# DLRM tower: embedding gathers, feature-interaction layers and a three-layer dense network

A Trainium2 kernel in raw Bass, and a series of changes to it. Each change is traced through the code, then its result is given.

The kernel scores 512 samples of 24 features with 16 values each, as one hand-synchronised program per engine. GpSimd gathers embedding rows into `emb` for tiles of 128 samples, the vector engine splits them into three bfloat16 parts in `xs`, and the tensor engine works through eight units of 64 samples. In `unit`, the matmuls of unit `u` are interleaved over twelve steps with `back` for unit `u - 1` and `front` for unit `u + 1`; the scalar engine moves most results from PSUM to SBUF, and the vector engine forms the products in `prod`. Eight PSUM banks are in use, and `misc` is shared in turn by transposes, join sums and Gram sums. Order between engines comes only from semaphores that count up, waited on with `wait_ge`.

## The inputs

The reference program's inputs, by name, type and shape:

~~~text
dense_ctx: float32 [512, 16]
ids: int32 [512, 24]
tbl_0: float32 [125000, 16]
tbl_1: float32 [1000, 16]
tbl_2: float32 [125000, 16]
tbl_3: float32 [1000, 16]
tbl_4: float32 [125000, 16]
tbl_5: float32 [1000, 16]
tbl_6: float32 [12500, 16]
tbl_7: float32 [1000, 16]
tbl_8: float32 [1250, 16]
tbl_9: float32 [125000, 16]
tbl_10: float32 [1000, 16]
tbl_11: float32 [1000, 16]
tbl_12: float32 [12500, 16]
tbl_13: float32 [1250, 16]
tbl_14: float32 [1000, 16]
tbl_15: float32 [1000, 16]
tbl_16: float32 [1250, 16]
tbl_17: float32 [1000, 16]
tbl_18: float32 [125000, 16]
tbl_19: float32 [12500, 16]
tbl_20: float32 [125000, 16]
tbl_21: float32 [1000, 16]
tbl_22: float32 [1250, 16]
tbl_23: float32 [125000, 16]
W_top1: float32 [208, 512]
b_top1: float32 [512]
W_top2: float32 [512, 256]
b_top2: float32 [256]
W_top3: float32 [256, 1]
L0_rec_W0: float32 [576, 64]
L0_rec_W1: float32 [1536, 64]
L0_rec_W2: float32 [1536, 64]
~~~

## The kernel

This version passes the check below.

~~~python
import concourse.bass as bass
from concourse import mybir
from contextlib import ExitStack
import numpy as np
F32 = mybir.dt.float32
BF16 = mybir.dt.bfloat16
I32 = mybir.dt.int32
ALU = mybir.AluOpType
ACT = mybir.ActivationFunctionType
AX = mybir.AxisListType
B, F, D, H = 512, 24, 16, 64
PARTS = 3
XP = PARTS * F
TILE_B = 128
TILES = B // TILE_B
UNIT_B = 64
UNITS = B // UNIT_B
GB = 8
GROUPS = UNIT_B // GB
CG = GROUPS // 2
CHUNK = CG * GB * D
FH = F // 2
PAIRS = F * (F + 1) // 2
PT = 3
PR = PAIRS // PT
W0K = 6
W0R = F * F // W0K
GF = (FH + 1) * GB
D_CTX, N1, N2 = 16, 512, 256
C_PAIR, C_SPREAD, C_JOIN, C_EYE = 0, PAIRS, PAIRS + FH * 128, PAIRS + FH * 128 + F
C_BF = C_EYE + 128
C_F32 = 128 + GB
def dlrm_tower(nc, a, out):
    ctx = ExitStack()
    with ctx:
        def sb(name, shape, dt=F32):
            return ctx.enter_context(nc.sbuf_tensor(name, shape, dt))
        def ps(name):
            return ctx.enter_context(nc.psum_tensor(name, [128, 512], F32))
        def sem(name):
            return ctx.enter_context(nc.semaphore(name))
        ids = sb("ids_sb", [128, TILES, F], I32)
        emb = sb("emb", [128, TILES, F * D])
        cbf = sb("cbf", [128, C_BF], BF16)
        cf = sb("cf", [128, C_F32])
        fold = sb("fold", [W0R, W0K, PAIRS])
        w0 = sb("w0", [W0R, W0K, H])
        w0p = sb("w0p", [PR, PT, H])
        w1 = sb("w1", [128, FH, H])
        w2 = sb("w2", [128, FH, H])
        wt1a = sb("wt1a", [128, N1])
        wt1b = sb("wt1b", [H + D_CTX, N1])
        wt2 = sb("wt2", [128, N1 // 128, N2])
        wt3 = sb("wt3", [128, N2 // 128])
        b1 = sb("b1", [128, N1 // 128])
        b2 = sb("b2", [128, N2 // 128])
        rest1 = sb("rest1", [128, F * D])
        xs = sb("xs", [128, D, XP], BF16)
        xt = sb("xt", [XP, 2, GROUPS * 128], BF16)
        xdiag = sb("xdiag", [128, 2, GROUPS, F + 1, GB])
        sq = sb("sq", [PR, PT, 2, CHUNK])
        x1 = sb("x1", [128, 2, 2, CHUNK])
        prod = sb("prod", [128, 3, 2, CHUNK])
        x2 = sb("x2", [128, CHUNK])
        x2t = sb("x2t", [128, CG, 128])
        gram = sb("gram", [128, UNITS * FH * UNIT_B])
        z12 = sb("z12", [128, B])
        z3d = sb("z3d", [H + D_CTX, B])
        h1 = sb("h1", [128, N1 // 128, B])
        h2 = sb("h2", [128, N2 // 128, B])
        y = sb("y", [1, B])
        spread_ps = [ps(f"spread{i}") for i in range(4)]
        x2_ps, x1_ps, pair_ps, misc = ps("x2_ps"), ps("x1_ps"), ps("pair_ps"), ps("misc")
        misc_bf = misc[:, :].bitcast(BF16)
        ids_in, cbf_in, cf_in, w0_in, w1_in, w2_in = (sem(n) for n in (
            "ids_in", "cbf_in", "cf_in", "w0_in", "w1_in", "w2_in"))
        top_in, ctx_in, ones_in = sem("top_in"), sem("ctx_in"), sem("ones_in")
        gathered = [sem(f"gathered{k}") for k in range(TILES)]
        split_step, split_done = sem("split_step"), sem("split_done")
        w0p_mm, w0p_done = sem("w0p_mm"), sem("w0p_done")
        xt_mm, xt_done = sem("xt_mm"), sem("xt_done")
        join_mm, xdiag_done = sem("join_mm"), sem("xdiag_done")
        pair_mm, sq_done = sem("pair_mm"), sem("sq_done")
        x1_mm, x1_done, z1_done = sem("x1_mm"), sem("x1_done"), sem("z1_done")
        spread_mm, prod_done, x2_mm, x2_done = sem("spread_mm"), sem("prod_done"), sem("x2_mm"), sem("x2_done")
        x2t_mm, x2t_done = sem("x2t_mm"), sem("x2t_done")
        gram_mm, gram_done = sem("gram_mm"), sem("gram_done")
        z3_mm, z3_done = sem("z3_mm"), sem("z3_done")
        h1_mm, h1_act, h1_dve = sem("h1_mm"), sem("h1_act"), sem("h1_dve")
        h2_mm, h2_act, h2_dve = sem("h2_mm"), sem("h2_act"), sem("h2_dve")
        y_mm, y_done, stored = sem("y_mm"), sem("y_done"), sem("stored")
        eye_f = cf[:, 0:128]
        block_mask = cf[:, 128:128 + GB]
        block = ctx.enter_context(nc.Block())
        @block.sync
        def _(sp):
            sp.dma_start(ids[:, :, :], a["ids"].rearrange("(t p) f -> p t f", p=TILE_B)).then_inc(ids_in, 16)
            sp.dma_start(fold[:, :, :], a["const_fold"].rearrange("(k p) n -> p k n", p=W0R)).then_inc(w0_in, 16)
            sp.dma_start(w0[:, :, :], a["L0_rec_W0"].rearrange("(k p) o -> p k o", p=W0R)).then_inc(w0_in, 16)
            sp.dma_start(cf[:, :], a["const_f32"][:, :]).then_inc(cf_in, 16)
            for w, name, got in ((w1, "L0_rec_W1", w1_in), (w2, "L0_rec_W2", w2_in)):
                rows = a[name].rearrange("(q t h) o -> q h t o", q=2, t=FH)
                for q in range(2):
                    sp.dma_start(w[H * q:H * q + H, :, :], rows[q]).then_inc(got, 16)
            sp.wait_ge(y_done, 1)
            sp.dma_start(out.rearrange("b o -> o b"), y[:, :]).then_inc(stored, 16)
            sp.wait_ge(stored, 16)
        @block.gpsimd
        def _(pool):
            for p in range(2):
                if p == 0:
                    pool.wait_ge(cf_in, 16)
                for g in range(GROUPS):
                    nc.gpsimd.tensor_copy(xdiag[:, p, g, F, :], block_mask).then_inc(ones_in, 1)
            pool.wait_ge(ids_in, 16)
            for k in range(TILES):
                for f in range(F):
                    nc.gpsimd.indirect_dma_start(
                        out=emb[:, k, f * D:(f + 1) * D], out_offset=None, in_=a[f"tbl_{f}"][:, :],
                        in_offset=bass.IndirectOffsetOnAxis(ap=ids[:, k, f:f + 1], axis=0),
                    ).then_inc(gathered[k], 16)
        @block.tensor
        def _(pe):
            def pair_sum(i, xt_half):
                k, c = i // 2, i % 2
                nc.tensor.matmul(pair_ps[0:PR, :], cbf[0:XP, C_PAIR + PR * k:C_PAIR + PR * (k + 1)],
                                 xt[:, xt_half, CHUNK * c:CHUNK * (c + 1)], start=True, stop=True).then_inc(pair_mm, 1)
            def spread(v, t, half):
                for c in range(2):
                    nc.tensor.matmul(spread_ps[2 * (t % 2) + c][:, :],
                                     cbf[0:XP, C_SPREAD + 128 * t:C_SPREAD + 128 * (t + 1)],
                                     xt[:, half, CHUNK * c:CHUNK * (c + 1)], start=True, stop=True).then_inc(spread_mm, 1)
            def back(w, half, t, with_front, last_unit=False):
                if t == 0:
                    pe.wait_ge(x2_done, w + 1)
                    pe.wait_ge(xdiag_done, w + 1)
                    if not last_unit:
                        pe.wait_ge(xdiag_done, w + 2)
                    for g in range(CG):
                        last = nc.tensor.transpose(misc[:, 128 * g:128 * (g + 1)], x2[:, 128 * g:128 * (g + 1)], eye_f)
                    last.then_inc(x2t_mm, 1)
                if t in (2, 4):
                    c = (t - 2) // 2
                    pe.wait_ge(x2t_done, w + 1)
                    if c == 0 and with_front:
                        pe.wait_ge(xt_done, w + 3)
                    if c == 1:
                        pe.wait_ge(gram_done, 2 * w + 1)
                    for g in range(CG):
                        for q in range(2):
                            n = (FH + q) * GB
                            last = nc.tensor.matmul(
                                misc[H * q:H * q + H, GF * g:GF * g + n], x2t[:, g, H * c:H * c + H],
                                xdiag[:, half, CG * c + g, FH * q:FH * q + FH + q, :].rearrange("p f b -> p (f b)"),
                                start=True, stop=True)
                    last.then_inc(gram_mm, 1)
            def front(v, half, rows, t, behind):
                if t == 1:
                    if behind:
                        pe.wait_ge(x2t_done, v - 1)
                    elif v > 0:
                        pe.wait_ge(xdiag_done, v)
                    for d in range(D):
                        last = nc.tensor.transpose(misc_bf[0:XP, UNIT_B * d:UNIT_B * (d + 1)], xs[rows:rows + UNIT_B, d, :],
                                                   cbf[rows:rows + UNIT_B, C_EYE + rows:C_EYE + rows + UNIT_B])
                    last.then_inc(xt_mm, 1)
                if t == 2:
                    pe.wait_ge(xt_done, v + 1)
                if 2 <= t <= 7:
                    i = t - 2
                    if i or behind or not isinstance(v, int) or v > 0:
                        pe.wait_ge(sq_done, 6 * v + i)
                    pair_sum(i, half)
                if t == 5:
                    if behind:
                        pe.wait_ge(gram_done, 2 * v - 2)
                    for g in range(GROUPS):
                        last = nc.tensor.matmul(misc[:, F * g:F * (g + 1)], xt[:, half, 128 * g:128 * (g + 1)],
                                                cbf[0:XP, C_JOIN:C_JOIN + F], start=True, stop=True)
                    last.then_inc(join_mm, 1)
                if t in (5, 7, 9):
                    k = (t - 5) // 2
                    pe.wait_ge(sq_done, 6 * v + 2 * k + 2)
                    if k == 0 and not (isinstance(v, int) and v == 0):
                        pe.wait_ge(x1_done, 4 * v)
                    for c in range(2):
                        last = nc.tensor.matmul(x1_ps[H * c:H * c + H, :], w0p[:, k, :], sq[:, k, c, :],
                                                start=(k == 0), stop=(k == PT - 1))
                    if k == PT - 1:
                        last.then_inc(x1_mm, 1)
            def unit(u, half, is_first, is_last):
                for t in range(FH):
                    n = FH * u + t
                    pe.wait_ge(prod_done, 2 * n + 2)
                    if t == FH - 2 and not is_last:
                        pe.wait_ge(xt_done, u + 2)
                    if t < FH - 2:
                        spread(u, t + 2, half)
                    elif not is_last:
                        spread(u + 1, t + 2 - FH, 1 - half)
                    if t == 0 and not is_first:
                        pe.wait_ge(x2_done, u)
                    for c in range(2):
                        last = nc.tensor.matmul(x2_ps[H * c:H * c + H, :], w1[:, t, :], prod[:, t % 3, c, :],
                                                start=(t == 0), stop=(t == FH - 1))
                    last.then_inc(x2_mm, 1)
                    if not is_first:
                        back(u - 1, 1 - half, t, not is_last)
                    if not is_last:
                        if t == 1 and half == 1:
                            pe.wait_ge(split_done, (u + 3) // 2)
                        front(u + 1, 1 - half, UNIT_B * (1 - half), t, not is_first)
            pe.wait_ge(w0_in, 32)
            for k in range(PT):
                for r in range(W0K):
                    last = nc.tensor.matmul(misc[0:PR, H * k:H * (k + 1)], fold[:, r, PR * k:PR * (k + 1)], w0[:, r, :],
                                            start=(r == 0), stop=(r == W0K - 1))
            last.then_inc(w0p_mm, 1)
            pe.wait_ge(cbf_in, 16)
            pe.wait_ge(cf_in, 16)
            pe.wait_ge(ones_in, 2 * GROUPS)
            pe.wait_ge(w0p_done, 1)
            pe.wait_ge(split_done, 1)
            for t in range(10):
                front(0, 0, 0, t, False)
            pe.wait_ge(w1_in, 32)
            for t in range(2):
                spread(0, t, 0)
            for u in range(UNITS):
                unit(u, u % 2, u == 0, u == UNITS - 1)
            for t in range(5):
                back(UNITS - 1, (UNITS - 1) % 2, t, False, True)
            pe.wait_ge(w2_in, 32)
            pe.wait_ge(gram_done, 2 * UNITS)
            pe.wait_ge(x1_done, 4 * UNITS)
            g_all = gram[:, :].rearrange("p (u f b) -> p f u b", f=FH, b=UNIT_B)
            for t in range(FH):
                for s in range(2):
                    last = nc.tensor.matmul(x1_ps[H * s:H * s + H, 0:B // 2], w2[:, t, :],
                                            g_all[:, t, UNITS // 2 * s:UNITS // 2 * (s + 1), :],
                                            start=(t == 0), stop=(t == FH - 1))
            last.then_inc(z3_mm, 1)
            pe.wait_ge(top_in, 16 * 6)
            pe.wait_ge(ctx_in, 32)
            pe.wait_ge(z1_done, UNITS)
            for m in range(N1 // 128):
                nc.tensor.matmul(spread_ps[m][:, :], wt1a[:, 128 * m:128 * (m + 1)], z12[:, :], start=True, stop=False)
            pe.wait_ge(z3_done, 2)
            for m in range(N1 // 128):
                nc.tensor.matmul(spread_ps[m][:, :], wt1b[:, 128 * m:128 * (m + 1)], z3d[:, :], start=False,
                                 stop=True).then_inc(h1_mm, 1)
            h2_ps = (x2_ps, pair_ps)
            for k in range(N1 // 128):
                pe.wait_ge((h1_act, h1_dve)[k % 2], k // 2 + 1)
                for m in range(N2 // 128):
                    last = nc.tensor.matmul(h2_ps[m][:, :], wt2[:, k, 128 * m:128 * (m + 1)], h1[:, k, :],
                                            start=(k == 0), stop=(k == N1 // 128 - 1))
                    if k == N1 // 128 - 1:
                        last.then_inc(h2_mm, 1)
            for k in range(N2 // 128):
                pe.wait_ge((h2_act, h2_dve)[k % 2], 1)
                last = nc.tensor.matmul(misc[0:1, :], wt3[:, k:k + 1], h2[:, k, :], start=(k == 0), stop=(k == N2 // 128 - 1))
            last.then_inc(y_mm, 1)
        @block.scalar
        def _(act):
            act.dma_start(cbf[:, :], a["const_bf16"][:, :]).then_inc(cbf_in, 16)
            act.dma_start(wt1a[:, :], a["W_top1"][0:128, :]).then_inc(top_in, 16)
            act.dma_start(wt1b[0:H, :], a["W_top1"][128:128 + H, :]).then_inc(top_in, 16)
            act.dma_start(wt1b[H:H + D_CTX, :], a["W_top1"][128 + H:, :]).then_inc(top_in, 16)
            act.dma_start(wt2[:, :, :], a["W_top2"].rearrange("(k p) n -> p k n", p=128)).then_inc(top_in, 16)
            act.dma_start(wt3[:, :], a["W_top3"][:, :]).then_inc(top_in, 16)
            act.dma_start(b1[:, :], a["b_top1"][:, :]).then_inc(top_in, 16)
            act.dma_start(b2[:, :], a["b_top2"][:, :]).then_inc(ctx_in, 16)
            act.dma_start(z3d[H:H + D_CTX, :], a["dense_t"][:, :]).then_inc(ctx_in, 16)
            def copy(o, i):
                return nc.scalar.activation(o, i, ACT.Copy)
            def x2_copy(w):
                act.wait_ge(x2_mm, FH * (w + 1))
                copy(x2[:, :], x2_ps[:, :]).then_inc(x2_done, 1)
            def back(w, t):
                if t == 0:
                    act.wait_ge(x2t_mm, w + 1)
                    copy(x2t[:, :, :].rearrange("p g m -> p (g m)"), misc[:, :]).then_inc(x2t_done, 1)
                if t in (2, 4):
                    c = (t - 2) // 2
                    act.wait_ge(gram_mm, 2 * w + c + 1)
                    sums = misc[:, 0:CG * GF].rearrange("p (g f b) -> p g f b", g=CG, b=GB)
                    here = gram[:, bass.ds(w * FH * UNIT_B, FH * UNIT_B)]
                    here = here.rearrange("p (f c g b) -> p c g f b", f=FH, c=2, g=CG)
                    copy(here[:, c], sums[:, :, 0:FH, :])
                    zs = z12[H:2 * H, bass.ds(w * UNIT_B + c * CG * GB, CG * GB)]
                    copy(zs.rearrange("p (g b) -> p g b", g=CG), sums[H:2 * H, :, FH, :]).then_inc(gram_done, 1)
            def front(v, half, t):
                if t == 1:
                    act.wait_ge(xt_mm, v + 1)
                    copy(xt[:, half, :].rearrange("p (g d b) -> p g d b", g=GROUPS, d=D),
                         misc_bf[0:XP, :].rearrange("p (d g b) -> p g d b", d=D, g=GROUPS)).then_inc(xt_done, 1)
                if 2 <= t <= 7:
                    i = t - 2
                    if i == 0 and not (isinstance(v, int) and v == 0):
                        act.wait_ge(x1_mm, v)
                    act.wait_ge(pair_mm, 6 * v + i + 1)
                    nc.scalar.activation(sq[:, i // 2, i % 2, :], pair_ps[0:PR, :], ACT.Square).then_inc(sq_done, 1)
                if t == 9:
                    act.wait_ge(x1_mm, v + 1)
                    for c in range(2):
                        for q in range(2):
                            copy(x1[H * q:H * q + H, half, c, :], x1_ps[H * c:H * c + H, :]).then_inc(x1_done, 1)
            act.wait_ge(w0p_mm, 1)
            copy(w0p[:, :, :].rearrange("p k o -> p (k o)"), misc[0:PR, 0:PT * H]).then_inc(w0p_done, 1)
            for t in range(10):
                front(0, 0, t)
            for u in range(UNITS):
                if u > 0:
                    x2_copy(u - 1)
                for t in range(FH):
                    if u > 0:
                        back(u - 1, t)
                    if u < UNITS - 1:
                        front(u + 1, (u + 1) % 2, t)
            x2_copy(UNITS - 1)
            for t in range(5):
                back(UNITS - 1, t)
            act.wait_ge(z3_mm, 1)
            for s in range(2):
                copy(z3d[0:H, B // 2 * s:B // 2 * (s + 1)], x1_ps[H * s:H * s + H, 0:B // 2]).then_inc(z3_done, 1)
            act.wait_ge(top_in, 16 * 6)
            act.wait_ge(ctx_in, 32)
            for m in (0, 2):
                act.wait_ge(h1_mm, m + 1)
                nc.scalar.activation(h1[:, m, :], spread_ps[m][:, :], ACT.Relu, bias=b1[:, m:m + 1]).then_inc(h1_act, 1)
            act.wait_ge(h2_mm, 1)
            nc.scalar.activation(h2[:, 0, :], x2_ps[:, :], ACT.Relu, bias=b2[:, 0:1]).then_inc(h2_act, 1)
            act.wait_ge(y_mm, 1)
            copy(y[:, :], misc[0:1, :]).then_inc(y_done, 1)
        @block.vector
        def _(dve):
            def split(k, step):
                parts = xs[:, :, :].rearrange("p d (s f) -> p s f d", s=PARTS)
                x = emb[:, k, :].rearrange("p (f d) -> p f d", d=D)
                r = rest1[:, :].rearrange("p (f d) -> p f d", d=D)
                if step == 0:
                    dve.wait_ge(gathered[k], 16 * F)
                    nc.vector.tensor_copy(parts[:, 0], x).then_inc(split_step, 1)
                if step == 1:
                    dve.wait_ge(split_step, 3 * k + 1)
                    nc.vector.tensor_tensor(r, x, parts[:, 0], ALU.subtract).then_inc(split_step, 1)
                if step == 2:
                    dve.wait_ge(split_step, 3 * k + 2)
                    nc.vector.tensor_copy(parts[:, 1], r).then_inc(split_step, 1)
                if step == 3:
                    dve.wait_ge(split_step, 3 * k + 3)
                    nc.vector.tensor_tensor(parts[:, 2], r, parts[:, 1], ALU.subtract).then_inc(split_done, 1)
            def front(v, half, t):
                if t == 7:
                    dve.wait_ge(join_mm, v + 1)
                    shape = [128, GROUPS, F, GB]
                    x = misc[:, 0:GROUPS * F].rearrange("p (g f) -> p g f", g=GROUPS)
                    nc.vector.tensor_tensor(xdiag[:, half, :, 0:F, :], x.unsqueeze(3).broadcast_to(shape),
                                            block_mask.unsqueeze(1).unsqueeze(1).broadcast_to(shape),
                                            ALU.mult).then_inc(xdiag_done, 1)
            def sum_x1(u, half):
                here = z12[0:H, bass.ds(u * UNIT_B, UNIT_B)].rearrange("p (g b) -> p g b", g=GROUPS)
                nc.vector.tensor_reduce(here, x1[0:H, half, :, :].rearrange("p c (g d b) -> p (c g) b d", g=CG, d=D),
                                        AX.X, ALU.add).then_inc(z1_done, 1)
            for s in range(4):
                split(0, s)
            dve.wait_ge(cf_in, 16)
            for t in range(11):
                front(0, 0, t)
            for u in range(UNITS):
                for t in range(FH):
                    n = FH * u + t
                    if t == 0:
                        dve.wait_ge(x1_done, 4 * (u + 1))
                    for c in range(2):
                        dve.wait_ge(spread_mm, 2 * n + c + 1)
                        if n >= 3:
                            dve.wait_ge(x2_mm, n - 2)
                        nc.vector.tensor_tensor(prod[:, t % 3, c, :], spread_ps[2 * (t % 2) + c][:, :],
                                                x1[:, u % 2, c, :], ALU.mult).then_inc(prod_done, 1)
                    if t == 2:
                        sum_x1(u, u % 2)
                    if u < UNITS - 1:
                        front(u + 1, (u + 1) % 2, t)
                    if u % 2 == 0 and u // 2 + 1 < TILES and t >= FH - 4:
                        split(u // 2 + 1, t - (FH - 4))
            for m in (1, 3):
                dve.wait_ge(h1_mm, m + 1)
                nc.vector.tensor_scalar(h1[:, m, :], spread_ps[m][:, :], b1[:, m:m + 1], 0.0, ALU.add,
                                        ALU.max).then_inc(h1_dve, 1)
            dve.wait_ge(ctx_in, 32)
            dve.wait_ge(h2_mm, 2)
            nc.vector.tensor_scalar(h2[:, 1, :], pair_ps[:, :], b2[:, 1:2], 0.0, ALU.add, ALU.max).then_inc(h2_dve, 1)
def constants():
    import ml_dtypes
    pairs = [(i, j) for i in range(F) for j in range(i, F)]
    fold = np.zeros((F * F, PAIRS), np.float32)
    add = np.zeros((F, PAIRS), np.float32)
    for m, (i, j) in enumerate(pairs):
        add[i, m] = add[j, m] = 1
        if i != j:
            fold[i * F + j, m] = fold[j * F + i, m] = 0.5
        else:
            fold[i * F:(i + 1) * F, m] = -0.5
            fold[i::F, m] = -0.5
            fold[i * F + i, m] = 1
    spread = np.zeros((F, FH, 128), np.float32)
    for t in range(FH):
        spread[t, t, 0:H] = spread[t + FH, t, H:] = 1
    const_bf16 = np.zeros((128, C_BF), np.float32)
    const_bf16[0:XP, C_PAIR:C_SPREAD] = np.tile(add, (PARTS, 1))
    const_bf16[0:XP, C_SPREAD:C_JOIN] = np.tile(spread.reshape(F, -1), (PARTS, 1))
    const_bf16[0:XP, C_JOIN:C_EYE] = np.tile(np.eye(F, dtype=np.float32), (PARTS, 1))
    const_bf16[:, C_EYE:] = np.eye(128)
    const_f32 = np.zeros((128, C_F32), np.float32)
    const_f32[:, 0:128] = np.eye(128)
    const_f32[:, 128:] = np.tile(np.eye(GB), (D, 1))
    return fold, const_bf16.astype(ml_dtypes.bfloat16), const_f32
def kernel(**inputs):
    import concourse.bacc as bacc
    from concourse.bass_utils import run_bass_kernel_spmd as run
    nc = bacc.Bacc("TRN2", target_bir_lowering=False, num_devices=1)
    arrays = {n: np.ascontiguousarray(x) for n, x in inputs.items() if n != "dense_ctx"}
    arrays["dense_t"] = np.ascontiguousarray(np.asarray(inputs["dense_ctx"]).T)
    for name in ("W_top3", "b_top1", "b_top2"):
        arrays[name] = np.ascontiguousarray(arrays[name].reshape(-1, 128).T)
    arrays["const_fold"], arrays["const_bf16"], arrays["const_f32"] = constants()
    args = {n: nc.dram_tensor(n, x.shape, mybir.dt.from_np(x.dtype), kind="ExternalInput").ap()
            for n, x in arrays.items()}
    out = nc.dram_tensor("out", (B, 1), F32, kind="ExternalOutput").ap()
    dlrm_tower(nc, args, out)
    r = run(nc, [arrays], core_ids=[0])
    return r.results[0]["out"]
~~~

## The check

Each version is built for the chip and then run in the instruction-level simulator with its race detector on. The run must end, and the outputs must be finite and agree with the reference within bounds. A version can fail by a data race (a PSUM bank conflict among them), a semaphore race, a deadlock, NaN or inf, wrong values, a read of memory that it has not written, or a refusal by the build. The simulator fills memory that was never written with NaN and refuses most reads of bytes that still belong to an earlier tile.

## Change 1, to the kernel above

~~~diff
--- before.py
+++ after.py
@@ -41,6 +41,7 @@
             return ctx.enter_context(nc.semaphore(name))
         ids = sb("ids_sb", [128, TILES, F], I32)
         emb = sb("emb", [128, TILES, F * D])
+        cbf_f32 = sb("cbf_f32", [128, C_BF])
         cbf = sb("cbf", [128, C_BF], BF16)
         cf = sb("cf", [128, C_F32])
         fold = sb("fold", [W0R, W0K, PAIRS])
@@ -72,8 +73,8 @@
         spread_ps = [ps(f"spread{i}") for i in range(4)]
         x2_ps, x1_ps, pair_ps, misc = ps("x2_ps"), ps("x1_ps"), ps("pair_ps"), ps("misc")
         misc_bf = misc[:, :].bitcast(BF16)
-        ids_in, cbf_in, cf_in, w0_in, w1_in, w2_in = (sem(n) for n in (
-            "ids_in", "cbf_in", "cf_in", "w0_in", "w1_in", "w2_in"))
+        ids_in, cbf_in, cbf_done, cf_in, w0_in, w1_in, w2_in = (sem(n) for n in (
+            "ids_in", "cbf_in", "cbf_done", "cf_in", "w0_in", "w1_in", "w2_in"))
         top_in, ctx_in, ones_in = sem("top_in"), sem("ctx_in"), sem("ones_in")
         gathered = [sem(f"gathered{k}") for k in range(TILES)]
         split_step, split_done = sem("split_step"), sem("split_done")
@@ -263,7 +264,7 @@
             last.then_inc(y_mm, 1)
         @block.scalar
         def _(act):
-            act.dma_start(cbf[:, :], a["const_bf16"][:, :]).then_inc(cbf_in, 16)
+            act.dma_start(cbf_f32[:, :], a["const_sel"][:, :]).then_inc(cbf_in, 16)
             act.dma_start(wt1a[:, :], a["W_top1"][0:128, :]).then_inc(top_in, 16)
             act.dma_start(wt1b[0:H, :], a["W_top1"][128:128 + H, :]).then_inc(top_in, 16)
             act.dma_start(wt1b[H:H + D_CTX, :], a["W_top1"][128 + H:, :]).then_inc(top_in, 16)
@@ -363,6 +364,8 @@
                 here = z12[0:H, bass.ds(u * UNIT_B, UNIT_B)].rearrange("p (g b) -> p g b", g=GROUPS)
                 nc.vector.tensor_reduce(here, x1[0:H, half, :, :].rearrange("p c (g d b) -> p (c g) b d", g=CG, d=D),
                                         AX.X, ALU.add).then_inc(z1_done, 1)
+            dve.wait_ge(cbf_in, 16)
+            nc.vector.tensor_copy(cbf[:, :], cbf_f32[:, :]).then_inc(cbf_done, 1)
             for s in range(4):
                 split(0, s)
             dve.wait_ge(cf_in, 16)
@@ -393,7 +396,6 @@
             dve.wait_ge(h2_mm, 2)
             nc.vector.tensor_scalar(h2[:, 1, :], pair_ps[:, :], b2[:, 1:2], 0.0, ALU.add, ALU.max).then_inc(h2_dve, 1)
 def constants():
-    import ml_dtypes
     pairs = [(i, j) for i in range(F) for j in range(i, F)]
     fold = np.zeros((F * F, PAIRS), np.float32)
     add = np.zeros((F, PAIRS), np.float32)
@@ -408,15 +410,15 @@
     spread = np.zeros((F, FH, 128), np.float32)
     for t in range(FH):
         spread[t, t, 0:H] = spread[t + FH, t, H:] = 1
-    const_bf16 = np.zeros((128, C_BF), np.float32)
-    const_bf16[0:XP, C_PAIR:C_SPREAD] = np.tile(add, (PARTS, 1))
-    const_bf16[0:XP, C_SPREAD:C_JOIN] = np.tile(spread.reshape(F, -1), (PARTS, 1))
-    const_bf16[0:XP, C_JOIN:C_EYE] = np.tile(np.eye(F, dtype=np.float32), (PARTS, 1))
-    const_bf16[:, C_EYE:] = np.eye(128)
+    const_sel = np.zeros((128, C_BF), np.float32)
+    const_sel[0:XP, C_PAIR:C_SPREAD] = np.tile(add, (PARTS, 1))
+    const_sel[0:XP, C_SPREAD:C_JOIN] = np.tile(spread.reshape(F, -1), (PARTS, 1))
+    const_sel[0:XP, C_JOIN:C_EYE] = np.tile(np.eye(F, dtype=np.float32), (PARTS, 1))
+    const_sel[:, C_EYE:] = np.eye(128)
     const_f32 = np.zeros((128, C_F32), np.float32)
     const_f32[:, 0:128] = np.eye(128)
     const_f32[:, 128:] = np.tile(np.eye(GB), (D, 1))
-    return fold, const_bf16.astype(ml_dtypes.bfloat16), const_f32
+    return fold, const_sel, const_f32
 def kernel(**inputs):
     import concourse.bacc as bacc
     from concourse.bass_utils import run_bass_kernel_spmd as run
@@ -425,7 +427,7 @@
     arrays["dense_t"] = np.ascontiguousarray(np.asarray(inputs["dense_ctx"]).T)
     for name in ("W_top3", "b_top1", "b_top2"):
         arrays[name] = np.ascontiguousarray(arrays[name].reshape(-1, 128).T)
-    arrays["const_fold"], arrays["const_bf16"], arrays["const_f32"] = constants()
+    arrays["const_fold"], arrays["const_sel"], arrays["const_f32"] = constants()
     args = {n: nc.dram_tensor(n, x.shape, mybir.dt.from_np(x.dtype), kind="ExternalInput").ap()
             for n, x in arrays.items()}
     out = nc.dram_tensor("out", (B, 1), F32, kind="ExternalOutput").ap()
~~~

The selector constants are now loaded as float32 from `const_sel` into a new buffer `cbf_f32`, and the vector engine casts them into `cbf`, incrementing a new semaphore `cbf_done`. Two things are to be checked: whether every entry of `const_sel` survives the cast to bfloat16 exactly, and whether each tensor-engine read of `cbf` is ordered after the cast that writes it.

`add` and `spread` are zero arrays into which only 1 is stored, and the other two blocks of `const_sel` are `np.eye`. `np.tile` only repeats them, so every entry is 0 or 1, and bfloat16 holds both exactly. The cast covers all 128 by 1988 elements and follows `dve.wait_ge(cbf_in, 16)`, the full count of the one load of `cbf_f32`.

The tensor engine's `pe.wait_ge(cbf_in, 16)` now speaks only for `cbf_f32`, and no line waits on `cbf_done`. The matmuls before it read `fold` and `w0`. The first read of `cbf` is in the transposes of `front(0, 0, 0, t, False)` at `t == 1`, behind `pe.wait_ge(split_done, 1)`.

That increment belongs to step 3 of `split(0, s)`. The cast stands ahead of all four steps, and steps 1 to 3 each wait for the step before. The Trainium skill's page "PSUM — Partial Sum Buffer" states that VectorE's queue is strict FIFO and that an attached increment fires on completion. The cast is therefore finished before any tensor-engine read of `cbf`.

Verdict: it passes the check.

Result: the version passed the check.

## Change 2, on top of change 1

~~~diff
--- before.py
+++ after.py
@@ -217,7 +217,7 @@
                     last = nc.tensor.matmul(misc[0:PR, H * k:H * (k + 1)], fold[:, r, PR * k:PR * (k + 1)], w0[:, r, :],
                                             start=(r == 0), stop=(r == W0K - 1))
             last.then_inc(w0p_mm, 1)
-            pe.wait_ge(cbf_in, 16)
+            pe.wait_ge(cbf_done, 1)
             pe.wait_ge(cf_in, 16)
             pe.wait_ge(ones_in, 2 * GROUPS)
             pe.wait_ge(w0p_done, 1)
~~~

Before its first use of `cbf`, the tensor engine now waits for `cbf_done` to reach 1 instead of for `cbf_in` to reach 16. Two things are to be checked: whether every tensor-engine read of `cbf` comes after this wait in program order, and whether the vector engine can reach and finish the cast without needing anything the tensor engine issues after the wait.

The tensor engine reads `cbf` in four places: the identity in the transposes of `front`, the columns at `C_PAIR` in `pair_sum`, those at `C_JOIN` in the join matmuls, and those at `C_SPREAD` in `spread`. The first call of any of them is `front(0, 0, 0, t, False)`, below the new wait; the matmuls above it read `fold` and `w0`. The cast is the only writer of `cbf`, and its completion gives the single increment that the wait asks for. Every read is ordered after it.

The cast is the vector engine's first instruction and waits only for `cbf_in` at 16. That count comes from the scalar engine's first line, a load with no wait in front of it. Nothing in this chain belongs to the tensor engine.

The scalar engine later waits for `w0p_mm`, which the tensor engine supplies before the new wait from matmuls that need only `w0_in` at 32. The other start-up waits rest on loads, 16 GpSimd copies, the `w0p` copy and the first split. No circle can form.

Verdict: it passes the check.

Result: the version passed the check.

## Change 3, to the kernel above

~~~diff
--- before.py
+++ after.py
@@ -158,8 +158,6 @@
                 if t == 1:
                     if behind:
                         pe.wait_ge(x2t_done, v - 1)
-                    elif v > 0:
-                        pe.wait_ge(xdiag_done, v)
                     for d in range(D):
                         last = nc.tensor.transpose(misc_bf[0:XP, UNIT_B * d:UNIT_B * (d + 1)], xs[rows:rows + UNIT_B, d, :],
                                                    cbf[rows:rows + UNIT_B, C_EYE + rows:C_EYE + rows + UNIT_B])
~~~

The tensor-engine `front` no longer waits on `xdiag_done` before its transposes into `misc_bf` when `behind` is false and `v` is above 0. Two things are to be checked: whether the vector engine's read of the first unit's join sums in `misc` is ordered before the second unit's transposes overwrite them, and whether the `x2t_done` wait orders the transposes of all later units after the readers of `misc`.

The removed branch applied only where `behind` is false and `v > 0`, which is `front(1, ...)` called inside unit 0. The reader concerned is the vector engine's multiply from `misc` into `xdiag` for unit 0, in the loop `for t in range(11)` that runs before any product. Unit 0 on the tensor engine reaches `t == 1` only through `pe.wait_ge(prod_done, 2 * n + 2)` with `n` at 1, so four products are complete. All four stand behind the `xdiag` multiply, and the Trainium skill's page "PSUM — Partial Sum Buffer" gives VectorE a strict FIFO queue. The read is over before the transposes into `misc_bf`.

For `v` of 2 and more, unit `v - 1` runs `back(v - 2, ...)` at `t == 0`, whose wait on `xdiag_done` for `w + 2` equals `v`: the join sums of unit `v - 1` have been read. It then writes `misc`, and the scalar engine's copy into `x2t` raises `x2t_done` to `v - 1`. `front` waits for exactly that value at `t == 1`. Earlier Gram copies were awaited by the `gram_done` wait before the join matmuls, so no reader is left.

Verdict: it passes the check.

Result: the version passed the check.

## Change 4, to the kernel above

~~~diff
--- before.py
+++ after.py
@@ -183,6 +183,7 @@
                     pe.wait_ge(sq_done, 6 * v + 2 * k + 2)
                     if k == 0 and not (isinstance(v, int) and v == 0):
                         pe.wait_ge(x1_done, 4 * v)
+                        pe.wait_ge(z1_done, 2 * v)
                     for c in range(2):
                         last = nc.tensor.matmul(x1_ps[H * c:H * c + H, :], w0p[:, k, :], sq[:, k, c, :],
                                                 start=(k == 0), stop=(k == PT - 1))
~~~

For every unit after the first, the tensor-engine `front` now also waits for `z1_done` to reach `2 * v` before its first matmul into `x1_ps`. Two things are to be checked: whether the `x1_done` wait orders that matmul after the scalar engine's copies out of `x1_ps`, and whether `z1_done` can reach `2 * v` through `sum_x1` calls that need nothing issued after the wait.

At `t == 9` the scalar engine's `front` makes four copies out of `x1_ps`, each with `.then_inc(x1_done, 1)`. A count of `4 * v` therefore covers the copies of units 0 to `v - 1`, and that wait alone orders the first matmul after them.

`z1_done` rises by one per unit, in `sum_x1` at `t == 2` of the vector engine's unit. The first new wait is met in unit 0 at `t == 5`, inside `front(1, ...)`, and asks for 2. `sum_x1(0, 0)` supplies 1; the second increment is in unit 1. By then the tensor engine has issued `spread` for steps 0 to 7, so `spread_mm` stops at 16. The vector engine at `n` of 8 waits for 17, which comes from `spread(0, 8, 0)` at `t == 6`, behind the blocked wait. It never reaches unit 1, so `z1_done` stays at 1. The scalar engine stops too: `pair_mm` is 10 and its next square needs 11.

From `v` of 5 the wait would also exceed the eight increments that exist, but unit 1 is met first. The circle between tensor and vector engine is closed: a deadlock.

Verdict: it deadlocks.

Result: the version deadlocked.

~~~text
DeadlockException: Deadlock detected!
simulate(): machine quiescent with 51 timeline(s) still parked — deadlock:
  core 0 I-1601: parked on SemWait { wait: SyncWait { sync_type: semaphore, id: 121, ant_name: Some("pair_mm"), wait_mode: sem_ge_imm, wait_value: Some(11), wait_reg: None }, receive_overhead_ns: 8 }
  core 0 I-1603: parked on DeviceAcquire { device: Engine { engine: Activation, component: WAIT_STAGE }, role: OTHER, parts: DeviceParts { mask: 65535, mode: 0 } }
  core 0 I-1605: parked on DeviceAcquire { device: Engine { engine: Activation, component: WAIT_STAGE }, role: OTHER, parts: DeviceParts { mask: 65535, mode: 0 } }
  core 0 I-1606: parked on DeviceAcquire { device: Engine { engine: Activation, component: WAIT_STAGE }, role: OTHER, parts: DeviceParts { mask: 65535, mode: 0 } }
[cut]
~~~
